# A change to a kernel

A Trainium2 kernel in raw Bass. Each change is traced through the code before it is run; then its result is given, and at the end why.

## The inputs

From the reference program:

~~~python
kernel_name = 'mk_vit_tower_d1_tok_img1024_r4_e47d9e'
~~~

The reference program's inputs, by name, type and shape:

~~~text
x: float32 [64, 3, 96, 96]
L0_tok_cls_token: float32 [1, 1, 256]
L0_tok_cls_pos_embedding: float32 [1, 1, 256]
L0_tok_ln1_g: float32 [768]
L0_tok_ln1_b: float32 [768]
L0_tok_W: float32 [768, 256]
L0_tok_bias: float32 [256]
L0_tok_ln2_g: float32 [256]
L0_tok_ln2_b: float32 [256]
L0_attn_Wqkv: float32 [256, 768]
L0_attn_bqkv: float32 [768]
L0_attn_Wout: float32 [256, 256]
L0_attn_bout: float32 [256]
L0_ffn_W1: float32 [1024, 256]
L0_ffn_b1: float32 [1024]
L0_ffn_W2: float32 [256, 1024]
L0_ffn_b2: float32 [256]
~~~

## The kernel

This version passes the check below. Parts that the changes do not touch are left out, as marked.

~~~python
from contextlib import ExitStack
import numpy as np
import concourse.bass as bass
from concourse import mybir
ALU = mybir.AluOpType
ACT = mybir.ActivationFunctionType
AX = mybir.AxisListType
F32 = mybir.dt.float32
BF16 = mybir.dt.bfloat16
B, CH, IMG, PS = 64, 3, 96, 16
HP = IMG // PS
TOK = HP * HP + 1
D = 256
NH, HD = 16, 16
F = 1024
PD = CH * PS * PS
KP = PD // 128
NT = B * TOK // 128
RL = B * TOK - 128 * NT
COLS = B * TOK
NP = B // 2
PW = 2 * TOK
K3 = 3 * TOK
SPAN = 64 + TOK
V3 = 3 * TOK
VW = HD + 1
HC = NH // 2
VROW = 2 * HC * VW
LAG = 9
HB = LAG - 2
# ... lines 31 to 48 left out
    hot = row[:, None] % TOK == np.arange(TOK)[None, :]
# ... lines 50 to 58 left out
FTAB = 128 + NH + 2 + 2 + 2 + TOK + D
NTAB = FTAB + 2 * (NT + 1) * HD
# ... lines 61 to 70 left out
def vit_block(nc, a, out):
    with ExitStack() as ctx:
# ... lines 73 to 76 left out
        tab = sb("tab", [128, NTAB])
        ident = tab[:, 0:128]
        vmask_o, pmask_o = 128, 128 + NH
        taken_o = pmask_o + 2
        patch_o, cls_o, hot_o, pe_o = taken_o + 2, taken_o + 3, taken_o + 4, taken_o + 4 + TOK
        cos_o, sin_o = FTAB, FTAB + (NT + 1) * HD
        w_in = sb("w_in", [128, KP, D])
        byp = sb("byp", [128, 2 * KP + 2])
        b1n, g1, b_v = byp[:, 0:KP], byp[:, KP:2 * KP], byp[:, 2 * KP:2 * KP + 2]
        wide = sb("wide", [128, 2 * D + F])
        g2, fb1, fb2 = wide[:, 0:D], wide[:, D:D + F], wide[:, D + F:2 * D + F]
        w_qk = sb("w_qk", [128, 2, 2 * D])
        w_v = sb("w_v", [128, 2, D])
        w_o = sb("w_o", [128, 2, D])
        w1t = sb("w1t", [128, 2, F], BF16)
        w2t = sb("w2t", [128, 8, D], BF16)
        pos_rows = sb("pos_rows", [K3, 5 * D], BF16)
        PE_ROWS, C_ROWS, QK_ROWS, O_ROWS = (0, D), (D, 2 * D), (2 * D, 4 * D), (4 * D, 5 * D)
        hot = sb("hot", [K3, COLS], BF16)
        onesf = sb("onesf", [128, 128])
        ones_c = sb("ones_c", [128, 1])
        nhalf = sb("nhalf", [128, 1])
# ... lines 99 to 107 left out
        qkT = sb("qkT", [128, 6, COLS])
        vsc = nc.dram_tensor("vsc", (COLS + 16, VROW), F32, kind="Internal").ap()
        def carve(region, layout):
            at, made = 0, []
# ... lines 112 to 125 left out
        w_raw, offs, brow, bhi, bres, bmid = carve(early, [
            ([KP, D], F32), ([7 * D], F32), ([2 * D], F32), ([5 * D], BF16), ([5 * D], F32), ([5 * D], BF16)])
        cls0, cls1, b2n, bfix, qko = (offs[0:K3, a * D:b * D] for a, b in ((0, 1), (1, 2), (2, 3), (3, 4), (4, 7)))
# ... lines 129 to 133 left out
        later = carve(pix[:, GPX:NT * PD], 2 * [
            ([NH, 64], F32), ([HC, 2, TOK], F32), ([NH], F32), ([NH], F32), ([2, 128], BF16), ([D], F32)]
            + 4 * [([D], F32)] + 4 * [([2, 2, HC * VW], F32)])
        pr, pT, mx, rec, nT, ob = zip(later[:6], later[6:12])
# ... lines 138 to 151 stand in the diff
        ).split()
        S = {n: sem(n) for n in names}
        ld_x = [sem(f"ld_x{t}") for t in range(NT + 1)]
        def cols(canvas, t, n):
            return canvas[:, :, bass.ds(128 * t, n)]
        def spread_row(v, n, parts=128):
            return bass.AP(v.tensor, v.offset, [[0, parts], [1, n]])
        def two(name, shape, dt=F32):
# ... lines 160 to 167 left out
        hnT = [sb(f"hnT{u}", [128, 2, 128]) for u in range(HB)]
        vt = two("vt", [128, 2, HC, VW])
# ... lines 170 to 172 left out
        def rows(t):
            return RL if isinstance(t, int) and t == NT else 128
        def war(eng, s, t, behind=2):
            if not isinstance(t, int) or t >= behind:
                eng.wait_ge(S[s], t - behind + 1)
        def apart(eng, s, n):
            eng.wait_ge(s, n)
            eng.sem_inc(S["apart"], 1)
        ps_xT = bass.AP(ps, 0, [[4096, 128], [128, KP], [1, 128]])
        def ps_y(u):
            return ps[:, 2 + u, 0:D]
# ... lines 184 to 198 stand in the diff
            return (PW * p + PW - 1) // 128 + 1
        ps_z = ps[:, 0, 0:D]
        ps_nT = ps[:, 1, 0:D].rearrange("p (k c) -> p k c", k=2)
        ps_f = bass.AP(ps, 1024, [[4096, 128], [1, F]])
        ps_n2T = bass.AP(ps, 2048, [[4096, 128], [128, 8], [1, 128]])
# ... lines 204 to 206 left out
        @block.sync
        def _(sp):
            def load_x(t):
                n = rows(t)
# ... lines 211 to 225 stand in the diff
                sp.wait_ge(S["v_evac"], t + 1)
                sp.dma_start(vsc[128 * t:128 * t + n, :], vt[t % 2][0:n, :, :, :].rearrange("p e g c -> p (e g c)")
                             ).then_inc(S[f"v_stored{t % 2}"], 16)
            def load_values(p):
                if p < 4:
                    sp.wait_ge(S["v_zero"], p + 1)
                else:
                    sp.wait_ge(S["o_ready"], p - 3)
                for e in range(2):
                    src = bass.AP(vsc.tensor, PW * p * VROW + e * HC * VW,
                                  [[VROW, 48], [TOK * VROW, 2], [1, HC * VW]])
                    sp.dma_start(vb[p % 4][64 * e:64 * e + 48, :, e, :], src).then_inc(S[f"vb{p % 4}"], 16)
            sp.wait_ge(S["x_norm"], 6)
            sp.dma_start(w1[:], a["W1"].rearrange("(k p) n -> p k n", p=128)).then_inc(S["ld_f1"], 16)
            sp.dma_start(w2[:], a["W2"].rearrange("(k p) n -> p k n", p=128)).then_inc(S["ld_f2"], 16)
            for t in range(NT):
                store_values(t)
            sp.wait_ge(S["v_stored0"], 16 * (NT // 2))
            sp.wait_ge(S["v_stored1"], 16 * (NT // 2))
# ... lines 245 to 247 left out
            sp.wait_ge(S["v_stored0"], 16 * (NT // 2 + 1))
# ... lines 249 to 251 left out
            for t in range(NT + 1):
                sp.wait_ge(S["e_out"], t + 1)
                n = rows(t)
                sp.dma_start(flat_out[128 * t:128 * t + n, :], ob[t % 2][0:n, :]).then_inc(S[f"stored{t % 2}"], 16)
            sp.wait_ge(S["stored0"], 16 * (NT // 2 + 1))
# ... lines 257 to 269 stand in the diff
                    mm = pe.matmul(ps[0:K3, 7, 0:D], bass.AP(byp, 2 * KP + k, [[2 * KP + 2, 128], [0, K3]]),
                                   w_o[:, k, :], start=(k == 0), stop=(k == 1))
                mm.then_inc(S["orow"], 1)
            def add_rows(dst, t, which, only=False):
                a0, a1 = which
                return pe.matmul(dst, hot[:, bass.ds(128 * t, rows(t))], pos_rows[:, a0:a1], start=only, stop=True)
            def turn_pixels(t):
                pe.wait_ge(S["x_norm"], t + 1)
                war(pe, "x_evac", t, 1)
                n = rows(t)
                for k in range(KP):
                    mm = pe.transpose(ps_xT[:, k, 0:n], xn[t % 2][0:n, 128 * k:128 * k + 128], ident[0:n, 0:n])
                mm.then_inc(S["x_turned"], 1)
            def patch_product(t):
# ... lines 284 to 297 stand in the diff
            def value_product(t):
                pe.wait_ge(S["h_canvas"], min(t + HB - 1, NT + 1))
                war(pe, "v_evac", t, 1)
                if t == 0:
                    pe.wait_ge(S["ld_v"], 16)
                n = rows(t)
                for k in range(2):
                    mm = pe.matmul(ps_v[0:n, :], hnT[t % HB][:, k, 0:n], w_v[:, k, :], start=(k == 0), stop=(k == 1))
                mm.then_inc(S["v_ready"], 1)
            def turn_h(t):
                pe.wait_ge(S["h_norm"], t + 1)
                war(pe, "h_canvas", t, 1)
                war(pe, "v_evac", t, HB)
                n = rows(t)
                for k in range(2):
                    mm = pe.transpose(ps_hT[:, k, 0:n], hn[t % 2][0:n, 128 * k:128 * k + 128], ident[0:n, 0:n])
# ... lines 314 to 327 stand in the diff
                n = rows(t)
                for k in range(4):
                    mm = pe.transpose(ps_qkT[:, k, 0:n], qa[t % 2][0:n, 128 * k:128 * k + 128], ident[0:n, 0:n])
                mm.then_inc(S["qk_turned"], 1)
            def weight_total():
# ... lines 333 to 338 stand in the diff
                if live(s - LAG - 2, NT + 1):
                    turn_qk(s - LAG - 2)
                if live(s - 1, NT + 1):
                    if s == 15:
                        weight_total()
                    patch_product(s - 1)
                if live(s, NT + 1):
                    turn_pixels(s)
                if live(s - LAG, NT + 1):
                    qk_product(s - LAG)
# ... lines 349 to 357 stand in the diff
                war(pe, "s_sub", p, 1)
                for c in range(2):
                    for r in range(4):
                        for i in range(2):
                            at0 = PW * p + TOK * i
                            rhs = bass.AP(qkT, qkT[32 * r:32 * r + 32, 2 + c, at0:at0 + TOK].offset,
                                          [[6 * COLS, 32], [2 * COLS, 2], [1, TOK]])
                            dst = ps[64 * i:64 * i + TOK, r, 2 * TOK * c:2 * TOK * c + 2 * TOK]
                            mm = pe.matmul(dst.rearrange("p (e t) -> p e t", e=2),
                                           qkT[32 * r:32 * r + 32, c, at0:at0 + TOK], rhs, start=True, stop=True)
                mm.then_inc(S["s_ready"], 1)
            def turn_probs(p, b):
                pe.wait_ge(S["s_exp"], p + 1)
                war(pe, f"p_evac{b}", p, 1)
                for g in range(4):
                    at0 = 2 * 64 * (4 * (b - 4) + g)
                    flat = pr[p % 2][0:SPAN, :, :].rearrange("p h t -> p (h t)")
# ... lines 375 to 421 stand in the diff
            pe.wait_ge(S["w_done"], 2)
            def out_product(t):
                pe.wait_ge(S["o_canvas"], min(NP, (128 * t + 127) // PW + 1))
                war(pe, "r_sum", t, 1)
# ... lines 426 to 428 left out
                add_rows(ps_z[0:n, :], t, O_ROWS).then_inc(S["z_ready"], 1)
            def turn_n(t):
# ... lines 431 to 433 left out
                for k in range(2):
                    mm = pe.transpose(ps_nT[:, k, 0:n], hn[t % 2][0:n, 128 * k:128 * k + 128], ident[0:n, 0:n])
                mm.then_inc(S["n_turned"], 1)
            def up(t):
# ... lines 438 to 440 left out
                for j in range(2):
                    for k in range(2):
                        mm = pe.matmul(ps_f[0:n, 512 * j:512 * j + 512], nT[t % 2][:, k, 0:n],
                                       w1t[:, k, 512 * j:512 * j + 512], start=(k == 0), stop=(k == 1))
                mm.then_inc(S["f_ready"], 1)
            def turn_hidden(t):
# ... lines 447 to 449 left out
                for k in range(8):
                    mm = pe.transpose(ps_n2T[:, k, 0:n], hd[t % 3][0:n, 128 * k:128 * k + 128], ident[0:n, 0:n])
                mm.then_inc(S["f_turned"], 1)
            def down(t):
# ... lines 454 to 456 left out
                for k in range(8):
                    mm = pe.matmul(ps_e(t % 2)[0:n, :], n2T[t % 2][:, k, 0:n], w2t[:, k, :], start=(k == 0),
                                   stop=(k == 7))
                mm.then_inc(S["e_ready"], 1)
# ... lines 461 to 471 left out
            attention_step(NP + 1)
            ffn_step(0)
            attention_step(NP + 2)
            for s in range(1, NT + 8):
# ... lines 476 to 486 stand in the diff
                v.wait_ge(ld_x[t], 16)
                n = rows(t)
                for j in range(2):
                    v.bn_stats(st[t % 2][0:n, j, :], ximg[0:n, t, PD // 2 * j:PD // 2 * (j + 1)]
                               ).then_inc(S["x_stat"], 1)
            def pixel_mean(t):
                v.wait_ge(S["x_stat"], 2 * t + 2)
                war(v, "x_nmr", t)
                n = rows(t)
                v.bn_aggr(mv[t % 2][0:n, 0, :], st[t % 2][0:n, 0:2, :]).then_inc(S["x_aggr"], 1)
            def pixel_var(t):
                v.wait_ge(S["x_aggr"], t + 1)
                war(v, "x_norm", t)
                n = rows(t)
                v.tensor_scalar(rs[t % 2][0:n, 0:1], mv[t % 2][0:n, 0, 1:2], EPS, None, ALU.add
                                ).then_inc(S["x_var"], 1)
            def y_stats(t):
                v.wait_ge(S["y_ready"], t + 1)
                n = rows(t)
                v.bn_stats(st[t % 2][0:n, 2, :], ps_y(t % 2)[0:n, :]).then_inc(S["y_stat"], 1)
# ... lines 507 to 519 left out
            def h_first(t):
# ... lines 521 to 524 left out
                v.scalar_tensor_tensor(out=h[0:n, t, :], in0=ymid[t % 2][0:n, :], scalar=rs[t % 2][0:n, 1:2],
                                       in1=ps_pos[0:n, :], op0=ALU.mult, op1=ALU.add).then_inc(S["h_ready"], 1)
# ... lines 527 to 540 left out
            def tcol(o):
                return tab[0:K3, o:o + 1]
            def leave_out(out, part, less, src):
                return v.scalar_tensor_tensor(out=out, in0=part, scalar=tcol(taken_o + less), in1=src,
                                              op0=ALU.mult, op1=ALU.add)
            qo, py = slice(2 * D, 5 * D), slice(0, 2 * D)
# ... lines 547 to 590 stand in the diff
                v.wait_ge(S["w_sc"], 1)
                v.reciprocal(wrc[:, :], wsc[:, :]).then_inc(S["w_rc"], 1)
            def patch_step(s):
                if live(s - 3, NT + 1):
                    h_mean(s - 3)
                if live(s - LAG - 1, NT + 1):
                    rotate_cos(s - LAG - 1)
                if live(s - 3, NT + 1):
                    h_var(s - 3)
                if live(s - LAG - 1, NT + 1):
                    rotate_sin(s - LAG - 1)
                if live(s - 2, NT + 1):
                    y_stats(s - 2)
                if s == 16:
                    weight_scales()
                if live(s + 1, NT + 1):
                    pixel_stats(s + 1)
                if live(s - 2, NT + 1):
                    y_mean(s - 2)
                if live(s + 1, NT + 1):
                    pixel_mean(s + 1)
                if live(s - 2, NT + 1):
                    y_var(s - 2)
                if live(s + 1, NT + 1):
                    pixel_var(s + 1)
                if live(s - 2, NT + 1):
# ... lines 617 to 627 stand in the diff
                v.tensor_reduce(mx[u][0:SPAN, :].rearrange("p (r h) -> p r h", r=4), ps_s, AX.X, ALU.max
                                ).then_inc(S["s_max"], 1)
                v.wait_ge(S["s_max"], p + 1)
                war(v, "p_turned5", p)
                v.tensor_tensor(pr[u][0:SPAN, :, 0:TOK].rearrange("p (r h) t -> p r h t", r=4), ps_s,
                                mx[u][0:SPAN, :].rearrange("p (r h) -> p r h", r=4).unsqueeze(3)
                                .to_broadcast([SPAN, 4, 4, TOK]), ALU.subtract).then_inc(S["s_sub"], 1)
            def normalise(p):
                u = p % 2
# ... lines 637 to 644 stand in the diff
            def attention_step(s):
                if live(s - 3, NP):
                    normalise(s - 3)
                if live(s, NP):
# ... lines 649 to 652 left out
            v.wait_ge(S["qk_rot"], NT + 1)
            v.memset(ps[:, 6, 0:NH * VW], 1.0).then_inc(S["a_init"], 1)
            attention_step(1)
            v.wait_ge(S["qk_canvas"], NT + 1)
            v.memset(ps[:, 7, 0:NH * VW], 1.0).then_inc(S["a_init"], 1)
            for s in range(2, NP + 3):
                attention_step(s)
            def residual(t):
                v.wait_ge(S["z_ready"], t + 1)
                n = rows(t)
                v.tensor_tensor(h[0:n, t, :], ps_z[0:n, :], h[0:n, t, :], ALU.add).then_inc(S["r_sum"], 1)
# ... lines 664 to 682 left out
            def step_size(x, c, t):
                v.wait_ge(S[f"{x}_amax"], t + 1)
                n = rows(t)
                v.tensor_scalar(sc[t % 8][0:n, c + 1:c + 2], sc[t % 8][0:n, c:c + 1], EPS, 1.0 / QB, ALU.max,
                                ALU.mult).then_inc(S[f"{x}_xs"], 1)
            def steps_per_unit(x, c, t):
                v.wait_ge(S[f"{x}_xs"], t + 1)
# ... lines 690 to 695 stand in the diff
                n = rows(t)
                v.scalar_tensor_tensor(out=hd[t % 3][0:n, :], in0=ps_f[0:n, :], scalar=sc[t % 8][0:n, 3:4],
                                       in1=fb1[0:n, :], op0=ALU.mult, op1=ALU.add).then_inc(S["f_sum"], 1)
            def finish(t):
# ... lines 700 to 706 left out
                v.scalar_tensor_tensor(out=ob[u][0:n, :], in0=ps_e(u)[0:n, :], scalar=sc[t % 8][0:n, 7:8],
                                       in1=h[0:n, t, :], op0=ALU.mult, op1=ALU.add).then_inc(S["e_out"], 1)
# ... lines 709 to 731 left out
                if live(s - 2, NT + 1):
                    step_size("r", 0, s - 2)
            for s in range(NT + 10):
                ffn_step(s)
# ... lines 736 to 746 stand in the diff
                act.wait_ge(S["x_nmr"], t + 1)
                war(act, "x_turned", t)
                n = rows(t)
                act.activation(xn[t % 2][0:n, :], ximg[0:n, t, :], ACT.Identity, bias=nmr[t % 2][0:n, 0:1],
                               scale=rs[t % 2][0:n, 0:1]).then_inc(S["x_norm"], 1)
            def pixels_out(t):
                act.wait_ge(S["x_turned"], t + 1)
                war(act, "y_ready", t)
                n = rows(t)
                act.activation(xT[t % 2][:, :, 0:n], ps_xT[:, :, 0:n], ACT.Copy).then_inc(S["x_evac"], 1)
            def h_normal(t):
# ... lines 758 to 760 left out
                act.activation(hn[t % 2][0:n, :], h[0:n, t, :], ACT.Identity, bias=nmr[t % 2][0:n, 1:2],
                               scale=rs[t % 2][0:n, 2:3]).then_inc(S["h_norm"], 1)
            def h_out(t):
# ... lines 764 to 766 left out
                act.activation(hnT[t % HB][:, :, 0:n], ps_hT[:, :, 0:n], ACT.Copy).then_inc(S["h_canvas"], 1)
# ... lines 768 to 778 left out
            def qk_out(t):
                act.wait_ge(S["qk_turned"], t + 1)
                if t == 0:
                    act.wait_ge(S["b_done"], 2)
                n = rows(t)
                at0 = 128 * t
                act.activation(qkT[:, 0:2, at0:at0 + n], ps_qkT[:, 0:2, 0:n], ACT.Copy)
                for e in range(2):
                    ins = act.activation(qkT[:, 2 + 2 * e:4 + 2 * e, at0:at0 + n], ps_qkT[:, 2:4, 0:n], ACT.Copy,
                                         scale=tab[:, pmask_o + e:pmask_o + e + 1])
                ins.then_inc(S["qk_canvas"], 1)
            def patch_step(s):
                if live(s, NT + 1):
                    pixels_normal(s)
                if live(s - 4, NT + 1):
                    h_out(s - 4)
                if live(s - LAG - 1, NT + 1):
                    values_out(s - LAG - 1)
                if live(s - 3, NT + 1):
                    h_normal(s - 3)
                if live(s - LAG - 2, NT + 1):
                    qk_out(s - LAG - 2)
# ... lines 801 to 835 stand in the diff
                g0 = 4 * (b - 4)
                act.activation(pT[p % 2][0:SPAN, g0:g0 + 4, :, :], ps_pT(b), ACT.Copy).then_inc(S[f"p_evac{b}"], 1)
            def exponentials(p):
                act.wait_ge(S["s_sub"], p + 1)
                x = pr[p % 2][0:SPAN, :, 0:TOK]
# ... lines 841 to 848 stand in the diff
                if live(s, NP):
                    exponentials(s)
            attention_step(0)
            patch_step(NT + LAG + 2)
# ... lines 853 to 856 left out
            def tokens_rounded(t):
                act.wait_ge(S["r_rc"], t + 1)
                n = rows(t)
                act.activation(hn[t % 2][0:n, :], hn[t % 2][0:n, :], ACT.Identity, bias=magic[0:n, :],
                               scale=sc[t % 8][0:n, 2:3]).then_inc(S["r_rnd"], 1)
# ... lines 862 to 871 left out
            def hidden_rounded(t):
                act.wait_ge(S["f_rc"], t + 1)
                n = rows(t)
                act.activation(hd[t % 3][0:n, :], hd[t % 3][0:n, :], ACT.Identity, bias=magic[0:n, :],
                               scale=sc[t % 8][0:n, 6:7]).then_inc(S["f_rnd"], 1)
# ... lines 877 to 890 left out
                    tokens_rounded(s)
                if live(s - 3, NT + 1):
                    hidden_out(s - 3)
            for s in range(NT + 4):
# ... lines 895 to 901 stand in the diff
                pool.tensor_tensor(rs[u][0:n, i:i + 1], rs[u][0:n, i:i + 1], nhalf[0:n, :], ALU.pow
                                   ).then_inc(S[done], 1)
            def add_rotated(t):
                u = t % 2
                pool.wait_ge(S["qk_rot"], t + 1)
                n = rows(t)
                pool.tensor_tensor(qa[u][0:n, :], qa[u][0:n, :], qb[u][0:n, :], ALU.add).then_inc(S["qk_sum"], 1)
            def shift(i, c, t, ready, done):
                pool.wait_ge(S[ready], t + 1)
                n = rows(t)
                pool.tensor_scalar(nmr[t % 2][0:n, i:i + 1], mv[t % 2][0:n, c, 0:1], rs[t % 2][0:n, c:c + 1], -1.0,
                                   ALU.mult, ALU.mult).then_inc(S[done], 1)
            def patch_step(s):
                if live(s - 3, NT + 1):
                    inverse_root(2, s - 3, (s - 3) % 2, "h_var", "h_rstd")
                    shift(1, 2, s - 3, "h_rstd", "h_nmr")
                if live(s - LAG - 1, NT + 1):
                    add_rotated(s - LAG - 1)
                if live(s - 2, NT + 1):
                    inverse_root(1, s - 2, s % 2, "y_var", "y_rstd")
# ... lines 922 to 944 stand in the diff
            def ternary(i, wf, wt):
                pool.wait_ge(S["w_rc"], 1)
                pool.tensor_scalar(wf[:, :, :], wf[:, :, :], wrc[:, i:i + 1], MAGIC, ALU.mult, ALU.add
                                   ).then_inc(S["w_q"], 1)
                pool.wait_ge(S["w_q"], 2 * i + 1)
                pool.tensor_scalar(wf[:, :, :], wf[:, :, :], -MAGIC, 1.0, ALU.add, ALU.mult).then_inc(S["w_q"], 1)
# ... lines 951 to 954 left out
            pool.wait_ge(S["ld_wide"], 16)
            def add_down_offset(t):
                pool.wait_ge(S["r_norm"], t + 1)
                n = rows(t)
                pool.tensor_tensor(h[0:n, t, :], h[0:n, t, :], fb2[0:n, :], ALU.add).then_inc(S["r_bias"], 1)
            def token_shift(t):
# ... lines 961 to 963 left out
                pool.tensor_scalar(nms[t % 2][0:n, :], mv[t % 2][0:n, 3, 0:1], rs[t % 2][0:n, 3:4], -1.0,
                                   ALU.mult, ALU.mult).then_inc(S["r_nmr"], 1)
# ... lines 966 to 1030 left out
~~~

## The check

Each version is built for the chip and then run in the instruction-level simulator with its race detector on. The run must end, and the outputs must be finite and agree with the reference within bounds. A version can fail by a data race, a semaphore race, a deadlock, NaN or inf, wrong values, a read of memory that it has not written, or a refusal by the build. The simulator fills memory that was never written with NaN and refuses most reads of bytes that still belong to an earlier tile.

## Change 1, to the kernel above

~~~diff
--- before.py
+++ after.py
@@ -138,14 +138,14 @@
         at, vb = later[12:16], later[16:20]
         ps = ctx.enter_context(nc.psum_tensor("ps", [128, 8, 512], F32))
         names = (
-            "apart ld_tab ld_rot ld_w ld_byp ld_offs ld_wide ld_qk ld_v ld_o ld_f1 ld_f2 "
+            "apart ld_tab ld_pe ld_rot ld_w0 ld_w1 ld_byp ld_offs ld_rows ld_g2 ld_wide ld_qk ld_v ld_o ld_f1 ld_f2 "
             "cset crow bmix b_hi b_res b_mid b_done wg_done hot_done "
             "x_stat x_aggr x_var x_rstd x_nmr x_norm x_turned x_evac y_ready pos_ready y_stat y_aggr y_var y_rstd y_mid h_ready "
             "h_stat h_aggr h_var h_rstd h_nmr h_norm h_turned h_canvas qk_ready qk_rot qk_sum qk_turned qk_canvas "
             "w_abs w_tot w_sc w_rc w_q w_done "
             "orow v_ready v_evac v_ones v_stored0 v_stored1 v_zero p_zero vb0 vb1 vb2 vb3 "
             "a_init s_ready s_max s_sub s_exp p_turned4 p_turned5 p_evac4 p_evac5 "
-            "o_ready o_rec o_norm o_turned4 o_turned5 o_canvas4 o_canvas "
+            "o_ready o_rec o_norm o_turned o_canvas "
             "m_set z_ready r_sum r_stat r_aggr r_var r_rstd r_nmr r_norm r_amax r_xs r_rc r_dsc r_rnd r_bias n_turned "
             "n_evac f_ready f_sum f_gelu f_amax f_xs f_rc f_dsc f_rnd f_turned f_evac e_ready e_out "
             "stored0 stored1"
@@ -184,15 +184,18 @@
         ps_pos = ps[:, 4, 0:D]
         ps_hT = ps[:, 5, 0:D].rearrange("p (k c) -> p k c", k=2)
         ps_v = ps[:, 5, D:2 * D]
-        ps_qk = ps[:, 6, :]
+        def qk_bank(t):
+            return 3 if t > NT - LAG + 1 and t % 2 else 6
+        def ps_qk(t):
+            return ps[:, qk_bank(t), :]
         ps_qkT = ps[:, 7, :].rearrange("p (k c) -> p k c", k=4)
         ps_s = bass.AP(ps, 0, [[4096, SPAN], [512, 4], [TOK, 4], [1, TOK]])
         ps_w = ps[:, 2, D:D + 2]
-        O_AT = 4 * SPAN
+        O_AT = NH * VW
         def ps_pT(b):
             return bass.AP(ps, 512 * b, [[4096, SPAN], [SPAN, 4], [64, 2], [1, TOK]])
-        def ps_aT(b):
-            return bass.AP(ps, 512 * b + O_AT, [[4096, 128], [64, 2], [1, TOK]])
+        def ps_aT(u):
+            return bass.AP(ps, 512 * (6 + u) + O_AT, [[4096, 128], [SPAN, 2], [64, 2], [1, TOK]])
         def ps_o(u):
             return ps[0:SPAN, 6 + u, 0:NH * VW].rearrange("p (h c) -> p h c", c=VW)
         def tiles_of(p):
@@ -211,15 +214,27 @@
                 sp.dma_start(ximg[0:n, t, :], a["x"][128 * t:128 * t + n, :]).then_inc(ld_x[t], 16)
             w_rows = a["W"].rearrange("(k p) n -> p k n", p=128)
             load_x(0)
-            sp.dma_start(w_raw[:, 0:3, :], w_rows[:, 0:3, :]).then_inc(S["ld_w"], 16)
-            sp.dma_start(offs[0:48, :], spread_row(a["offsets"], 7 * D, 48)).then_inc(S["ld_offs"], 16)
+            sp.dma_start(w_raw[:, 0:3, :], w_rows[:, 0:3, :]).then_inc(S["ld_w0"], 16)
+            sp.dma_start(w_raw[:, 3:6, :], w_rows[:, 3:6, :]).then_inc(S["ld_w1"], 16)
             load_x(1)
+            load_x(2)
+            sp.wait_ge(S["ld_offs"], 16)
+            load_x(3)
+            sp.dma_start(offs[:, 4 * D:7 * D], spread_row(a["offsets"][4 * D:7 * D], 3 * D, 128)).then_inc(S["ld_rows"], 16)
+            sp.dma_start(w_o[:], a["Wo"].rearrange("(k p) n -> p k n", p=128)).then_inc(S["ld_o"], 16)
+            sp.wait_ge(S["x_norm"], 1)
+            load_x(4)
             sp.dma_start(w_qk[:], a["Wqk"].rearrange("(k p) n -> p k n", p=128)).then_inc(S["ld_qk"], 16)
-            load_x(2)
-            sp.dma_start(w_o[:], a["Wo"].rearrange("(k p) n -> p k n", p=128)).then_inc(S["ld_o"], 16)
-            load_x(3)
+            sp.wait_ge(S["x_norm"], 2)
+            load_x(5)
             sp.dma_start(w_v[:], a["Wv"].rearrange("(k p) n -> p k n", p=128)).then_inc(S["ld_v"], 16)
-            for t in range(4, NT + 1):
+            sp.wait_ge(S["x_norm"], 3)
+            load_x(6)
+            sp.dma_start(tab[:, FTAB:NTAB], a["table"][:, FTAB:NTAB]).then_inc(S["ld_rot"], 16)
+            sp.wait_ge(S["x_norm"], 4)
+            load_x(7)
+            sp.dma_start(wide[:, D:2 * D + F], spread_row(a["rows"][D:2 * D + F], D + F)).then_inc(S["ld_wide"], 16)
+            for t in range(8, NT + 1):
                 load_x(t)
             def store_values(t):
                 n = 128 if t < NT else RL + 16
@@ -257,13 +272,15 @@
             sp.wait_ge(S["stored1"], 16 * (NT // 2))
         @block.tensor
         def _(pe):
-            pe.wait_ge(S["ld_w"], 32)
-            pe.wait_ge(S["ld_byp"], 16)
-            for k in range(KP):
-                mm = pe.matmul(ps[0:K3, 6, 0:D], bass.AP(byp, k, [[2 * KP + 2, 128], [0, K3]]), w_raw[:, k, :],
-                               start=(k == 0), stop=(k == KP - 1))
-            mm.then_inc(S["crow"], 1)
-            pe.wait_ge(S["ld_tab"], 16)
+            def patch_offset():
+                pe.wait_ge(S["ld_w0"], 16)
+                pe.wait_ge(S["ld_byp"], 16)
+                for k in range(KP):
+                    if k == 3:
+                        pe.wait_ge(S["ld_w1"], 16)
+                    mm = pe.matmul(ps[0:K3, 6, 0:D], bass.AP(byp, k, [[2 * KP + 2, 128], [0, K3]]), w_raw[:, k, :],
+                                   start=(k == 0), stop=(k == KP - 1))
+                mm.then_inc(S["crow"], 1)
             def out_offset():
                 pe.wait_ge(S["ld_o"], 16)
                 for k in range(2):
@@ -284,14 +301,16 @@
                 pe.wait_ge(S["x_evac"], t + 1)
                 war(pe, "y_mid", t)
                 if t == 0:
-                    pe.wait_ge(S["wg_done"], 1)
+                    pe.wait_ge(S["wg_done"], 2)
                 n, dst = rows(t), ps_y(t % 2)
                 for k in range(KP):
                     pe.matmul(dst[0:n, :], xT[t % 2][:, k, 0:n], w_in[:, k, :], start=(k == 0), stop=False)
-                if t == 0:
-                    pe.wait_ge(S["hot_done"], 1)
-                    pe.wait_ge(S["b_done"], 1)
-                add_rows(dst[0:n, :], t, C_ROWS).then_inc(S["y_ready"], 1)
+                if t >= 2:
+                    product_offset(t)
+            def product_offset(t):
+                if t >= 2:
+                    pe.wait_ge(S["hot_done"], min(t, 16))
+                add_rows(ps_y(t % 2)[0:rows(t), :], t, C_ROWS).then_inc(S["y_ready"], 1)
             def position_rows(t):
                 war(pe, "h_ready", t, 1)
                 add_rows(ps_pos[0:rows(t), :], t, PE_ROWS, only=True).then_inc(S["pos_ready"], 1)
@@ -314,14 +333,16 @@
                 mm.then_inc(S["h_turned"], 1)
             def qk_product(t):
                 pe.wait_ge(S["h_canvas"], t + 1)
-                war(pe, "qk_rot", t, 1)
+                war(pe, "qk_rot", t, 2 if t > NT - LAG + 1 else 1)
                 if t == 0:
                     pe.wait_ge(S["ld_qk"], 16)
                     pe.wait_ge(S["b_done"], 2)
-                n = rows(t)
+                if qk_bank(t) == 3:
+                    pe.wait_ge(S["y_mid"], NT)
+                n, dst = rows(t), ps_qk(t)
                 for k in range(2):
-                    pe.matmul(ps_qk[0:n, :], hnT[t % HB][:, k, 0:n], w_qk[:, k, :], start=(k == 0), stop=False)
-                add_rows(ps_qk[0:n, :], t, QK_ROWS).then_inc(S["qk_ready"], 1)
+                    pe.matmul(dst[0:n, :], hnT[t % HB][:, k, 0:n], w_qk[:, k, :], start=(k == 0), stop=False)
+                add_rows(dst[0:n, :], t, QK_ROWS).then_inc(S["qk_ready"], 1)
             def turn_qk(t):
                 pe.wait_ge(S["qk_sum"], t + 1)
                 war(pe, "qk_canvas", t, 1)
@@ -333,6 +354,13 @@
                 pe.wait_ge(S["w_abs"], 2)
                 pe.wait_ge(S["y_mid"], 13)
                 pe.matmul(ps_w, onesf[:, :], wabs[:, :], start=True, stop=True).then_inc(S["w_tot"], 1)
+            def early_step(s):
+                turn_pixels(s)
+                patch_product(s - 1)
+                if s == 5:
+                    out_offset()
+                position_rows(s - 2)
+                turn_h(s - 3)
             def patch_step(s):
                 if live(s - 2, NT + 1):
                     position_rows(s - 2)
@@ -349,9 +377,24 @@
                     value_product(s - LAG)
                 if live(s - 3, NT + 1):
                     turn_h(s - 3)
-                if s == 0:
-                    out_offset()
-            for s in range(NT + LAG + 1):
+            pe.wait_ge(S["cset"], 1)
+            for i in range(13):
+                pe.matmul(ps[:, 7, 0:128], onesf[:, :], onesf[:, :], start=True, stop=True)
+            patch_offset()
+            pe.wait_ge(S["ld_tab"], 16)
+            turn_pixels(0)
+            patch_product(0)
+            turn_pixels(1)
+            patch_product(1)
+            turn_pixels(2)
+            pe.wait_ge(S["hot_done"], 1)
+            pe.wait_ge(S["b_done"], 1)
+            product_offset(0)
+            product_offset(1)
+            position_rows(0)
+            for s in range(3, LAG):
+                early_step(s)
+            for s in range(LAG, NT + LAG + 1):
                 patch_step(s)
             def scores(p):
                 pe.wait_ge(S["qk_canvas"], tiles_of(p))
@@ -375,47 +418,48 @@
                     mm = pe.transpose(ps[0:SPAN, b, SPAN * g:SPAN * g + SPAN], flat[:, at0:at0 + SPAN],
                                       ident[0:SPAN, 0:SPAN])
                 mm.then_inc(S[f"p_turned{b}"], 1)
-            def turn_out(p, b):
+            def turn_out(p):
                 pe.wait_ge(S["o_norm"], p + 1)
-                pe.wait_ge(S[f"p_evac{b}"], min(p + 2, NP))
-                war(pe, "o_canvas4" if b == 4 else "o_canvas", p, 1)
-                m = b - 4
-                pe.transpose(ps[:, b, O_AT:O_AT + SPAN], at[p % 4][0:SPAN, 128 * m:128 * m + 128],
-                             ident[0:SPAN, 0:SPAN]).then_inc(S[f"o_turned{b}"], 1)
+                for m in range(2):
+                    at0 = O_AT + SPAN * m
+                    mm = pe.transpose(ps[:, 6 + p % 2, at0:at0 + SPAN], at[p % 4][0:SPAN, 128 * m:128 * m + 128],
+                                      ident[0:SPAN, 0:SPAN])
+                mm.then_inc(S["o_turned"], 1)
             def keep_warm(p):
-                war(pe, "o_norm", p)
-                pe.matmul(ps[:, 6 + p % 2, NH * VW:512], onesf[:, :], tab[:, 0:512 - NH * VW], start=True, stop=True)
+                pe.matmul(ps[:, 6 + p % 2, O_AT:512], onesf[:, :], tab[:, 0:512 - O_AT], start=True, stop=True)
             def attend(p):
+                war(pe, "o_canvas", p)
+                if p < 2:
+                    pe.wait_ge(S["a_init"], p + 1)
                 keep_warm(p)
                 pe.wait_ge(S["p_evac4"], p + 1)
                 pe.wait_ge(S["p_evac5"], p + 1)
                 pe.wait_ge(S[f"vb{p % 4}"], 32 * (p // 4 + 1))
                 for g in range(HC):
                     for i in range(2):
-                        rhs = vb[p % 4][0:SPAN, i, :, VW * g:VW * g + VW]
+                        rhs = vb[p % 4][:, i, :, VW * g:VW * g + VW]
                         dst = ps[64 * i:64 * i + TOK, 6 + p % 2, 2 * VW * g:2 * VW * g + 2 * VW]
-                        mm = pe.matmul(dst.rearrange("p (e c) -> p e c", e=2), pT[p % 2][0:SPAN, g, i, :], rhs,
+                        mm = pe.matmul(dst.rearrange("p (e c) -> p e c", e=2), pT[p % 2][:, g, i, :], rhs,
                                        start=True, stop=True)
                 mm.then_inc(S["o_ready"], 1)
             def attention_step(s):
                 if live(s, NP):
                     scores(s)
                 if live(s - 3, NP):
-                    turn_out(s - 3, 5)
-                    turn_out(s - 3, 4)
+                    turn_out(s - 3)
                 if live(s - 2, NP):
                     attend(s - 2)
                 if live(s - 1, NP):
                     turn_probs(s - 1, 4)
                     turn_probs(s - 1, 5)
             pe.wait_ge(S["y_mid"], NT + 1)
+            pe.wait_ge(S["qk_rot"], NT)
             attention_step(0)
             patch_step(NT + LAG + 1)
             pe.wait_ge(S["h_ready"], NT + 1)
             pe.wait_ge(S["v_evac"], NT + 1)
             attention_step(1)
             patch_step(NT + LAG + 2)
-            pe.wait_ge(S["a_init"], 2)
             for s in range(2, NP + 1):
                 attention_step(s)
             pe.wait_ge(S["ld_o"], 16)
@@ -476,11 +520,11 @@
                 ffn_step(s)
         @block.vector
         def _(v):
-            v.memset(onesf[:, :], 1.0)
+            v.memset(onesf[:, :], 1.0).then_inc(S["cset"], 1)
+            v.memset(nhalf[:, :], -0.5).then_inc(S["cset"], 1)
             v.memset(ones_c[:, :], 1.0)
             v.memset(less_magic[:, :], -MAGIC)
             v.memset(magic[:, :], MAGIC).then_inc(S["m_set"], 1)
-            v.memset(nhalf[:, :], -0.5).then_inc(S["cset"], 1)
             def htile(t):
                 return h[:, :, :].rearrange("p t d -> p (t d)")[:, bass.ds(D * t, D)]
             def pixel_stats(t):
@@ -547,44 +591,54 @@
             pixel_stats(0)
             pixel_mean(0)
             pixel_var(0)
+            v.wait_ge(S["ld_byp"], 16)
+            for half in range(2):
+                v.wait_ge(S[f"ld_w{half}"], 16)
+                for k in range(3 * half, 3 * half + 3):
+                    ins = v.tensor_scalar(w_in[:, k, :], w_raw[:, k, :], g1[:, k:k + 1], None, ALU.mult)
+                ins.then_inc(S["wg_done"], 1)
+            pixel_stats(1)
+            pixel_mean(1)
+            pixel_var(1)
             v.wait_ge(S["ld_tab"], 16)
-            v.wait_ge(S["ld_offs"], 32)
+            v.wait_ge(S["ld_offs"], 16)
             v.tensor_tensor(cls0, cls0, cls1, ALU.add).then_inc(S["bmix"], 1)
+            v.wait_ge(S["ld_pe"], 16)
             v.scalar_tensor_tensor(out=b2n, in0=b2n, scalar=tcol(patch_o), in1=tab[0:K3, pe_o:pe_o + D],
+                                   op0=ALU.mult, op1=ALU.add).then_inc(S["bmix"], 1)
+            v.wait_ge(S["bmix"], 2)
+            v.scalar_tensor_tensor(out=brow[0:K3, 0:D], in0=cls0, scalar=tcol(cls_o), in1=b2n,
                                    op0=ALU.mult, op1=ALU.add).then_inc(S["bmix"], 1)
             v.wait_ge(S["crow"], 1)
             v.tensor_tensor(bfix, ps[0:K3, 6, 0:D], bfix, ALU.add).then_inc(S["bmix"], 1)
-            v.wait_ge(S["bmix"], 2)
-            v.scalar_tensor_tensor(out=brow[0:K3, 0:D], in0=cls0, scalar=tcol(cls_o), in1=b2n,
-                                   op0=ALU.mult, op1=ALU.add).then_inc(S["bmix"], 1)
-            v.wait_ge(S["bmix"], 3)
+            v.wait_ge(S["bmix"], 4)
             v.tensor_scalar(brow[0:K3, D:2 * D], bfix, tcol(patch_o), None, ALU.mult).then_inc(S["bmix"], 1)
+            pixel_stats(2)
+            pixel_mean(2)
+            pixel_var(2)
             v.wait_ge(S["b_hi"], 1)
             leave_out(bres[0:K3, py], bhi[0:K3, py], 0, brow[0:K3, :]).then_inc(S["b_res"], 1)
             v.wait_ge(S["b_mid"], 1)
             leave_out(pos_rows[:, py], bmid[0:K3, py], 1, bres[0:K3, py]).then_inc(S["b_done"], 1)
-            v.wait_ge(S["orow"], 1)
-            v.tensor_tensor(qko[:, 2 * D:3 * D], ps[0:K3, 7, 0:D], qko[:, 2 * D:3 * D], ALU.add).then_inc(S["bmix"], 1)
-            v.wait_ge(S["b_hi"], 2)
-            leave_out(bres[0:K3, qo], bhi[0:K3, qo], 0, qko).then_inc(S["b_res"], 1)
             nh = 2 * NH
             def rotate_cos(t):
                 u = t % 2
                 v.wait_ge(S["qk_ready"], t + 1)
                 war(v, "qk_turned", t)
                 n = rows(t)
+                if t == 0:
+                    v.wait_ge(S["ld_rot"], 16)
                 cosb = bass.AP(tab, cos_o + HD * t, [[NTAB, n], [0, nh], [1, HD]])
                 v.tensor_tensor(qa[u][0:n, :].rearrange("p (h d) -> p h d", d=HD),
-                                ps_qk[0:n, :].rearrange("p (h d) -> p h d", d=HD), cosb, ALU.mult)
+                                ps_qk(t)[0:n, :].rearrange("p (h d) -> p h d", d=HD), cosb, ALU.mult)
             def rotate_sin(t):
                 u = t % 2
                 n = rows(t)
                 sinb = bass.AP(tab, sin_o + HD * t, [[NTAB, n], [0, nh], [HD // 2, 2], [1, HD // 2]])
-                turned = bass.AP(ps, 6 * 512 + 1, [[4096, n], [HD, nh], [-1, 2], [2, HD // 2]])
+                turned = bass.AP(ps, qk_bank(t) * 512 + 1, [[4096, n], [HD, nh], [-1, 2], [2, HD // 2]])
                 v.tensor_tensor(qb[u][0:n, :].rearrange("p (h a i) -> p h a i", a=2, i=HD // 2), turned, sinb,
                                 ALU.mult).then_inc(S["qk_rot"], 1)
-            v.wait_ge(S["ld_wide"], 16)
-            v.wait_ge(S["ld_rot"], 16)
+            v.wait_ge(S["ld_g2"], 16)
             def weight_scales():
                 v.wait_ge(S["w_tot"], 1)
                 v.tensor_scalar(wsc[:, :], ps_w, 1.0 / NW, EPS, ALU.mult, ALU.max).then_inc(S["w_sc"], 1)
@@ -617,11 +671,18 @@
                     y_centre(s - 2)
                     h_first(s - 2)
                     h_stats(s - 2)
-            patch_step(0)
-            v.wait_ge(S["b_mid"], 2)
-            leave_out(pos_rows[:, qo], bmid[0:K3, qo], 1, bres[0:K3, qo]).then_inc(S["b_done"], 1)
-            for s in range(1, NT + LAG + 1):
+            for s in range(2, NT + LAG + 1):
                 patch_step(s)
+                if s == 5:
+                    v.wait_ge(S["ld_rows"], 16)
+                    v.wait_ge(S["orow"], 1)
+                    v.tensor_tensor(qko[:, 2 * D:3 * D], ps[0:K3, 7, 0:D], qko[:, 2 * D:3 * D], ALU.add).then_inc(S["bmix"], 1)
+                if s == 6:
+                    v.wait_ge(S["b_hi"], 2)
+                    leave_out(bres[0:K3, qo], bhi[0:K3, qo], 0, qko).then_inc(S["b_res"], 1)
+                if s == 8:
+                    v.wait_ge(S["b_mid"], 2)
+                    leave_out(pos_rows[:, qo], bmid[0:K3, qo], 1, bres[0:K3, qo]).then_inc(S["b_done"], 1)
             def soften(p):
                 u = p % 2
                 v.wait_ge(S["s_ready"], p + 1)
@@ -637,8 +698,7 @@
                 v.wait_ge(S["o_ready"], p + 1)
                 v.reciprocal(rec[u][0:SPAN, :].unsqueeze(2), ps_o(u)[:, :, HD:VW]).then_inc(S["o_rec"], 1)
                 v.wait_ge(S["o_rec"], p + 1)
-                war(v, "o_turned4", p, 4)
-                war(v, "o_turned5", p, 4)
+                war(v, "o_turned", p, 4)
                 v.tensor_tensor(at[p % 4][0:SPAN, :].rearrange("p (h c) -> p h c", c=HD), ps_o(u)[:, :, 0:HD],
                                 rec[u][0:SPAN, :].unsqueeze(2).to_broadcast([SPAN, NH, HD]), ALU.mult
                                 ).then_inc(S["o_norm"], 1)
@@ -690,6 +750,8 @@
                 n = rows(t)
                 v.reciprocal(sc[t % 8][0:n, c + 2:c + 3], sc[t % 8][0:n, c + 1:c + 2]).then_inc(S[f"{x}_rc"], 1)
             def hidden_sum(t):
+                if t == 0:
+                    v.wait_ge(S["ld_wide"], 16)
                 v.wait_ge(S["f_ready"], t + 1)
                 v.wait_ge(S["r_dsc"], t + 1)
                 war(v, "f_turned", t, 3)
@@ -736,11 +798,10 @@
         @block.scalar
         def _(act):
             act.dma_start(byp[:], a["by_partition"]).then_inc(S["ld_byp"], 16)
-            act.dma_start(tab[:, 0:FTAB], a["table"][:, 0:FTAB]).then_inc(S["ld_tab"], 16)
-            act.dma_start(w_raw[:, 3:6, :], a["W"].rearrange("(k p) n -> p k n", p=128)[:, 3:6, :]).then_inc(S["ld_w"], 16)
-            act.dma_start(offs[48:112, :], spread_row(a["offsets"], 7 * D, 64)).then_inc(S["ld_offs"], 16)
-            act.dma_start(wide[:, :], spread_row(a["rows"], 2 * D + F)).then_inc(S["ld_wide"], 16)
-            act.dma_start(tab[:, FTAB:NTAB], a["table"][:, FTAB:NTAB]).then_inc(S["ld_rot"], 16)
+            act.dma_start(tab[:, 0:pe_o], a["table"][:, 0:pe_o]).then_inc(S["ld_tab"], 16)
+            act.dma_start(offs[0:K3, 0:4 * D], spread_row(a["offsets"][0:4 * D], 4 * D, K3)).then_inc(S["ld_offs"], 16)
+            act.dma_start(tab[:, pe_o:FTAB], a["table"][:, pe_o:FTAB]).then_inc(S["ld_pe"], 16)
+            act.dma_start(wide[:, 0:D], spread_row(a["rows"][0:D], D)).then_inc(S["ld_g2"], 16)
             act.preload_act_table(ACT.Exp)
             def pixels_normal(t):
                 act.wait_ge(ld_x[t], 16)
@@ -801,35 +862,35 @@
                 if live(s, NT + 1):
                     pixels_out(s)
             pixels_normal(0)
-            act.wait_ge(S["ld_w"], 32)
-            act.wait_ge(S["ld_byp"], 16)
-            for k in range(KP):
-                ins = act.activation(w_in[:, k, :], w_raw[:, k, :], ACT.Copy, scale=g1[:, k:k + 1])
-            ins.then_inc(S["wg_done"], 1)
+            pixels_normal(1)
             pixels_out(0)
             qo, py = slice(2 * D, 5 * D), slice(0, 2 * D)
             act.wait_ge(S["bmix"], 5)
             act.activation(bhi[0:K3, py], brow[0:K3, :], ACT.Copy).then_inc(S["b_hi"], 1)
             act.wait_ge(S["b_res"], 1)
             act.activation(bmid[0:K3, py], bres[0:K3, py], ACT.Copy).then_inc(S["b_mid"], 1)
-            act.wait_ge(S["bmix"], 6)
-            act.activation(bhi[0:K3, qo], qko, ACT.Copy).then_inc(S["b_hi"], 1)
-            act.wait_ge(S["b_res"], 2)
-            act.activation(bmid[0:K3, qo], bres[0:K3, qo], ACT.Copy).then_inc(S["b_mid"], 1)
-            for s in range(1, NT + LAG + 2):
+            pixels_normal(2)
+            pixels_out(1)
+            pixels_out(2)
+            for s in range(3, NT + LAG + 2):
                 patch_step(s)
-                if s == 10:
+                if s == 5:
+                    act.wait_ge(S["bmix"], 6)
+                    act.activation(bhi[0:K3, qo], qko, ACT.Copy).then_inc(S["b_hi"], 1)
+                if s == 7:
+                    act.wait_ge(S["b_res"], 2)
+                    act.activation(bmid[0:K3, qo], bres[0:K3, qo], ACT.Copy).then_inc(S["b_mid"], 1)
+                if s == 11:
                     act.wait_ge(S["ld_f1"], 16)
                     act.activation(w1t[:, :, :], w1[:, :, :], ACT.Abs, accum_out=wabs[:, 0:1]).then_inc(S["w_abs"], 1)
-                if s == 12:
+                if s == 13:
                     act.wait_ge(S["ld_f2"], 16)
                     act.activation(w2t[:, :, :], w2[:, :, :], ACT.Abs, accum_out=wabs[:, 1:2]).then_inc(S["w_abs"], 1)
-            def attended_out(p, b):
-                act.wait_ge(S[f"o_turned{b}"], p + 1)
-                act.wait_ge(S[f"p_turned{b}"], min(p + 3, NP))
+            def attended_out(p):
+                act.wait_ge(S["o_turned"], p + 1)
                 at0 = PW * p
-                act.activation(qkT[:, b - 4, at0:at0 + PW].rearrange("p (i t) -> p i t", i=2), ps_aT(b), ACT.Copy
-                               ).then_inc(S["o_canvas4" if b == 4 else "o_canvas"], 1)
+                act.activation(qkT[:, 0:2, at0:at0 + PW].rearrange("p m (i t) -> p m i t", i=2), ps_aT(p % 2), ACT.Copy
+                               ).then_inc(S["o_canvas"], 1)
             def probs_out(p, b):
                 act.wait_ge(S[f"p_turned{b}"], p + 1)
                 war(act, "o_ready", p)
@@ -841,8 +902,7 @@
                 act.activation(x, x, ACT.Exp, scale=HD ** -0.5).then_inc(S["s_exp"], 1)
             def attention_step(s):
                 if live(s - 3, NP):
-                    attended_out(s - 3, 4)
-                    attended_out(s - 3, 5)
+                    attended_out(s - 3)
                 if live(s - 1, NP):
                     probs_out(s - 1, 4)
                     probs_out(s - 1, 5)
@@ -895,7 +955,7 @@
                 ffn_step(s)
         @block.gpsimd
         def _(pool):
-            pool.wait_ge(S["cset"], 1)
+            pool.wait_ge(S["cset"], 2)
             def inverse_root(i, t, u, ready, done):
                 pool.wait_ge(S[ready], t + 1)
                 n = rows(t)
@@ -922,23 +982,32 @@
                 if live(s + 1, NT + 1):
                     inverse_root(0, s + 1, (s + 1) % 2, "x_var", "x_rstd")
                     shift(0, 0, s + 1, "x_rstd", "x_nmr")
-            inverse_root(0, 0, 0, "x_var", "x_rstd")
-            shift(0, 0, 0, "x_rstd", "x_nmr")
+            def hot_columns(b0, b1):
+                pool.tensor_scalar(hot[:, TOK * b0:TOK * b1].rearrange("p (b t) -> p b t", t=TOK),
+                                   bass.AP(tab, hot_o, [[NTAB, K3], [0, b1 - b0], [1, TOK]]), 1.0, None, ALU.mult
+                                   ).then_inc(S["hot_done"], 1)
+            for t in range(2):
+                inverse_root(0, t, t, "x_var", "x_rstd")
+                shift(0, 0, t, "x_rstd", "x_nmr")
             pool.wait_ge(S["ld_tab"], 16)
-            pool.tensor_scalar(hot[:, :].rearrange("p (b t) -> p b t", t=TOK),
-                               bass.AP(tab, hot_o, [[NTAB, K3], [0, B], [1, TOK]]), 1.0, None, ALU.mult
-                               ).then_inc(S["hot_done"], 1)
-            for u in range(2):
-                ins = pool.memset(vt[u][:, :, :, :], 1.0)
-            ins.then_inc(S["v_ones"], 1)
-            for s in range(NT + 3):
+            hot_columns(0, 7)
+            inverse_root(0, 2, 0, "x_var", "x_rstd")
+            shift(0, 0, 2, "x_rstd", "x_nmr")
+            for s in range(2, NT + 3):
+                if s <= 16:
+                    hot_columns(4 * s - 1, min(B, 4 * s + 3))
+                if s == 6:
+                    for u in range(2):
+                        ins = pool.memset(vt[u][:, :, :, :], 1.0)
+                    ins.then_inc(S["v_ones"], 1)
                 patch_step(s)
             pool.wait_ge(S["x_norm"], NT)
             for u in range(4):
                 pool.memset(vb[u][:, :, :, :], 0.0).then_inc(S["v_zero"], 1)
                 patch_step(NT + 3 + u)
             for u in range(2):
-                ins = pool.memset(pr[u][:, :, TOK:64], 0.0)
+                pool.memset(pr[u][:, :, TOK:64], 0.0)
+                ins = pool.memset(pT[u][:, :, :, :], 0.0)
             ins.then_inc(S["p_zero"], 1)
             for s in range(NT + 7, NT + LAG + 2):
                 patch_step(s)
~~~

### Trace

1. Hunks in order.
- Names: adds `ld_pe`, `ld_w0/1`, `ld_rows`, `ld_g2`, `o_turned`; drops `ld_w`, `o_turned4/5`, `o_canvas4`.
- `ps_qk(t)` uses bank 6 or 3; `O_AT` becomes 272; `ps_aT` moves to banks 6 and 7.
- Sync loads reordered and paced by `x_norm`; `offs[:, 4D:7D]` on 128 partitions.
- `patch_offset` becomes a function; `product_offset` split off, waits `hot_done`.
- `qk_product`: new `qk_rot` lag, `y_mid` wait.
- PE prologue: 13 warm matmuls into bank 7, `early_step`.
- `turn_out`, `keep_warm`, `attend` in banks 6/7; `pT`, `vb` read on 128 partitions; `a_init` wait moved.
- Vector: `cset` twice, `w_in` scaling, prologue unrolled, `qo` rows delayed, table waits moved.
- Scalar: loads split, prologue unrolled, `attended_out` merged.
- Pool: `hot` in pieces, `vt` memset later, `pT` zeroed.

2. Constants: TOK 37, COLS 2368, NT 18, RL 64, NP 32, PW 74, K3 111, SPAN 101, VW 17, LAG 9, HB 7.

3. Does `hot_done` cover the columns read? Piece 1 covers images 0..6, columns below 259; count k≥2 covers columns below 37(4k+3). Tiles 0 and 1 need 256 under count 1. t=2 needs 384 and has 407; t=15 needs 2048 and has 2331; s=16 gives `hot_columns(63, 64)`, count 16, 2368. `position_rows(t)` follows `product_offset(t)` on PE. Covered on every trip.

4. Is the prologue free of cycles? PE `turn_pixels(1)` waits `x_evac` 1, given by `pixels_out(0)` before the `bmix` 5 wait. `turn_pixels(2)` needs `x_norm` 3 and `x_evac` 2; scalar gives them after `b_hi` and `b_mid`, which need vector's `bmix` 5 and `b_res` 1. Vector runs `pixel_var(2)` before `b_res`: `x_norm` 1 is given. `pixel_mean(2)` needs `x_nmr` 1, given by pool. `bmix` 5 needs `crow`, issued first on PE, and `ld_offs`, `ld_pe` from the scalar queue. But `patch_product(1)` precedes `turn_pixels(2)` and waits `x_evac` 2: scalar reaches `pixels_out(1)` after `pixels_normal(2)`, whose `war(act, "x_turned", 2)` needs 1, given. `pixels_out(2)` waits `war(act, "y_ready", 2)` = 1, which `product_offset(0)` gives after `turn_pixels(2)`, needing only `b_done` 1. No cycle. `y_ready` 1 also guards `xT[0]`, read by the earlier matmuls of `patch_product(0)`; the Trainium skill ("PSUM — Partial Sum Buffer") states matmuls complete in program order.

5. Open groups: `patch_product(0)` in bank 2 and (1) in bank 3 stay open across transposes into `ps_xT`, banks 0 and 1 (768 columns). Different banks, so the written-bits survive.

6. Stat slots. `pixel_stats(2)` overwrites `st[0]` read by `pixel_mean(0)`; `pixel_var(0)` waited `x_aggr` 1. `rs[0][:,0]` rewritten by `pixel_var(2)` after `x_norm` 1. Vector loop from s=2 covers pixels 3 on and y tiles 0 on; pool likewise; scalar from s=3 covers `h_normal(0)`. PE `early_step(3..8)` covers `patch_product(2..7)`, `position_rows(1..6)`, `turn_h(0..5)`; the omitted calls are not live before s=9. Nothing is skipped.

7. `bmix` counts: 1, 2, wait 2, 3, 4, wait 4, 5, then 6 at s=5. The waits 5 and 6 match.

8. Bank 7 early. Warm matmuls wait `cset` 1 (`onesf`). `out_offset()` writes it on the same engine, one row tile. Vector reads it after `orow`. `turn_qk(0)` writes it at s=11, after `qk_product(0)` waited `b_done` 2, which follows `b_hi` 2 and `bmix` 6. Bank 6: `bfix` read precedes `b_done` 1. `byp` was waited in `patch_offset`.

9. Does the delayed `qo` chain deadlock? Vector after step 5 waits `orow` (PE `early_step(5)` after `patch_product(4)`, needing `y_mid` 3 from vector step 4). Scalar after step 5 waits `bmix` 6; vector step 5 needs `y_ready` 4 and `x_norm` 5, from scalar step 4. Vector after step 6 waits `b_hi` 2; after step 8 `b_mid` 2, from scalar after step 7, which needs `x_nmr` 8 from vector step 6 and `h_normal(4)` from vector step 7. Scalar step 7 completes without vector step 9. PE step 9 waits `b_done` 2 from vector after step 8, which needs `y_ready` 7 and `pos_ready` 7, both by `early_step(8)`. The chain closes.

10. Semaphores of loads: each new name has one DMA. `ld_rows` writes partitions 111..127 of `offs`; it had partitions up to 112 before, its carve is left out. Columns are disjoint from `ld_offs`. `w1`, `w2` loads wait `x_norm` 6 as before. `ld_wide`: vector waits before `fb1`, pool before `fb2`. `ld_rot` is waited at t=0.

11. Bank 3 for qk. `t > 10 and t % 2` gives 11, 13, 15, 17. `ps_y(1)` is bank 3, last used by t=17; the wait `y_mid` 18 covers its reads. `qk_product(11)` sits at PE step 20; `y_mid` 18 comes at vector step 19, available. `war` lag 2: t=12 (bank 6) waits `qk_rot` 11, the rotation of tile 10; t=13 waits 12, tile 11; t=18 waits 17, tile 16. `scores(0)` writes banks 0..3 after the new `qk_rot` 18, tile 17's read. Vector gives it at step 27, inside its loop, from `qk_product(17)` at step 26. Scores overwrite with `start=True`.

12. Banks 6/7 in attention. `turn_out` writes columns 272..473, inside 512; `ps_aT` reads up to 272+101+64+36 = 473. `turn_out(p)` waits `o_norm` p+1, so vector's reads of that bank are done. `attend(p+2)` waits `o_canvas` p+1, after the scalar read, which also implies `o_norm` p+1, the removed wait. `normalise(p+2)` follows `o_ready`. Cycle check: PE step s issues `turn_out(s-3)` before `attend(s-2)`, which needs `o_canvas` s-3 from scalar step s-1, and `p_evac` from the same step. Scalar step s-1 needs `o_turned` from PE step s-1. Closed.

13. `a_init`: `attend(0)` at PE step 2 waits 1, `attend(1)` waits 2. Bank 7's memset follows `qk_canvas` 19. `attended_out(0)` overwrites `qkT` columns 0..73, read by `scores(0)` and written long before. Ordered through `o_turned`.

14. `pT` on 128 partitions: rows 101..127 come from the pool memset, `vb` rows are all zeroed, so the products are 0. Is the memset ordered before `probs_out(0)` and `attend(0)`? `p_zero` now sits on the last `pT` memset; its waiter is left out. `turn_probs` reads `pr[:, :, 37:64]`, zeroed under `p_zero`, so PE or an upstream engine is ordered after it; `probs_out` follows `p_turned`, `attend` follows `p_evac`. `pT` is carved from `pix` beside `pr` and `vb`, cleared after `x_norm` 18. One increment after several memsets on disjoint buffers has the same form as `v_ones`. The `vt` memset at pool s=6 precedes `values_out(0)`; the `v_ones` waiter is left out.

15. Legality: `tensor_scalar` with an fp32 pointer on vector, SBUF only; fp32 transposes into PSUM; the four-dimensional activation matches `ps_pT`. No space grows.

16. No certain fault was found. The riskiest new access is the shared use of banks 6/7 by `turn_out`, scalar and `attend`, closed by `war(pe, "o_canvas", p)` and the `o_norm` wait; next comes the `pT` memset under `p_zero`. A pass is expected.

Verdict before the run: it passes the check (chance of passing: 77 in 100).

### Result

The version passed the check. It also gave the right result on a Trainium2 chip.

## Why change 1 passed

A near version failed with a data race:

~~~text
RaceCondition: Serialization hazard (Pool instruction with Q7 core 6 writing SBUF partitions 96-111 then Pool instruction with Q7 core 0 writing SBUF partitions 96-111): the earlier instruction is Pool instruction #138 and engine Pool is only synchronized with Pool instructions through #133 when the current instruction issues; two Q7 cores both reading, or both writing, the same 16 SBUF partitions at the same time can corrupt data and hang the Pool engine (seen on trn2 hardware). Make the Pool engine wait for the earlier instruction's completion before it issues the current one.
Earlier instruction:
[cut]
~~~

From that version to this one:

~~~diff
--- before.py
+++ after.py
@@ -1008,5 +1008,5 @@
             for u in range(2):
                 pool.memset(pr[u][:, :, TOK:64], 0.0)
-                ins = pool.memset(pT[u][96:128, :, :, :], 0.0)
+                ins = pool.memset(pT[u][:, :, :, :], 0.0)
             ins.then_inc(S["p_zero"], 1)
             for s in range(NT + 7, NT + LAG + 2):
~~~

The weakest place was the new zeroing of `pT`. `attend` now reads `pT[p % 2][:, g, i, :]` on 128 partitions, while `probs_out` writes only `0:SPAN`, so partitions 101..127 need a writer. `pool.memset(pT[u][:, :, :, :], 0.0)` supplies it and starts at partition 0, like its neighbour `pool.memset(pr[u][:, :, TOK:64], 0.0)`.

The near version wrote `pT[u][96:128, :, :, :]`. Its message names Q7 core 6 and then core 0 writing partitions 96-111 with no wait between them. The likely pair is the `pr` memset, where core 6 serves 96-111, and the `pT` memset starting at 96, which the message gives to core 0; the instructions are cut from the message.

The deciding rule comes from the message: two different Q7 cores reading, or writing, the same 16 partitions need a completion wait, whatever the bytes. With every memset starting at partition 0, one core serves each group of 16 throughout, so no such pair arises.

The near version on the chip: not run.

The trace in hindsight. The pass was forecast without the cause that the near version shows: step 14 closed the memsets on "disjoint buffers" and likeness to `v_ones`, but the near version's buffers were equally disjoint; the shared start at partition 0 protects them. Steps 3, 4, 9, 11 and 12 carried the forecast.

Step 4, "`patch_product(1)` precedes `turn_pixels(2)` and waits `x_evac` 2... No cycle", holds. Step 15, "matches `ps_pT`", is true of the rank and the steps; the partition count and the first free count differ. Step 14's "`vb` rows are all zeroed" is false at the time of the read: `load_values` fills `vb[p % 4][64 * e:64 * e + 48, :, e, :]`, so rows 101..111 hold loaded values, and the products there are 0 because `pT` is 0. Step 4's "needing only `b_done` 1" leaves out the wait on `hot_done` 1 before `product_offset(0)`; the pool gives that count without `turn_pixels(2)`, so its conclusion stands.

Steps 10 and 14 rested on left-out lines: the body of `carve`, which sets the partitions of `offs` and `pT` (the calls with their free shapes are printed), and the `p_zero` and `v_ones` waiters. The result settles these for this run.

To carry over. When a Pool instruction is added beside another Pool instruction with no wait between them, compare their start partitions as well as their bytes: a slice starting at partition 96 after a full-height write was reported as two Q7 cores on the same 16 partitions.
